# A change to a kernel

A Trainium2 kernel in Tile for eight cores. Each change is traced through the code before it is run; then its result is given, and at the end why.

## The inputs

From the reference program:

~~~python
kernel_name = 'mk_seq_postln_d1_jaxref_r8_c03fac'
~~~

The reference program's inputs, by name, type and shape, before any split over the cores:

~~~text
L0_attn_x: bfloat16 [1, 2048, 128]
L0_attn_Wq: bfloat16 [128, 128]
L0_attn_Wk: bfloat16 [128, 128]
L0_attn_Wv: bfloat16 [128, 256]
L0_attn_Wg: bfloat16 [128, 256]
L0_attn_Wgk1: bfloat16 [128, 16]
L0_attn_Wgk2: bfloat16 [16, 128]
L0_attn_bgk2: bfloat16 [128]
L0_attn_Wo: bfloat16 [256, 128]
L0_attn_g_norm_weight: bfloat16 [64]
L0_ffn_Wr: bfloat16 [128, 8]
L0_ffn_br: bfloat16 [8]
L0_ffn_W1: bfloat16 [8, 128, 512]
L0_ffn_b1: bfloat16 [8, 512]
L0_ffn_W2: bfloat16 [8, 512, 128]
L0_ffn_b2: bfloat16 [8, 128]
~~~

## The kernel

This version passes the check below.

~~~python
import concourse.bass as bass
from concourse import mybir
from concourse.masks import make_identity
ACT = mybir.ActivationFunctionType
OP = mybir.AluOpType
BF = mybir.dt.bfloat16
F32 = mybir.dt.float32
U16 = mybir.dt.uint16
ET = mybir.EngineType
def input_shard_spec():
    return {"L0_attn_x": (None, ("core_a", "core_b", "hbm"), None)}
def kernel(tc, ins, outs):
    nc = tc.nc
    PE, DV, SC, GP, SY = nc.tensor, nc.vector, nc.scalar, nc.gpsimd, nc.sync
    x, out = ins["L0_attn_x"], outs[0]
    def sync_dep(frm, to, why):
        tc.add_manual_dep(frm.ins, to.ins.name, mybir.DependencyInfo(mybir.DependencyClass.Sync, mybir.DependencyReason.DATA), reason=why)
    with tc.sbuf_pool(name="sb", bufs=1) as sb, tc.sbuf_pool(name="wk", bufs=4) as wk, tc.psum_pool(name="psd", bufs=1) as psd, tc.psum_pool(name="ps", bufs=7) as psp:
        def T(shape, dt, name):
            return sb.tile(shape, dt, name=name)
        def PS(shape, dt=F32, name="p"):
            return psp.tile(shape, dt, name=name, tag="ps")
        SC.preload_act_table_set("natural_log_exp_and_others")
        xn = T([128, 2, 128], BF, "xn")
        SY.dma_start(out=xn[:], in_=x[0].rearrange("(p t) d -> p t d", t=2))
        wg1 = T([128, 16], BF, "wg1")
        SC.dma_start(out=wg1[:], in_=ins["L0_attn_Wgk1"][:, :])
        wg2 = T([17, 128], BF, "wg2")
        SY.dma_start(out=wg2[0:16, :], in_=ins["L0_attn_Wgk2"][:, :])
        SC.dma_start(out=wg2[16:17, :], in_=ins["L0_attn_bgk2"][:].unsqueeze(0))
        wkv = T([128, 384], BF, "wkv")
        SY.dma_start(out=wkv[:, 0:128], in_=ins["L0_attn_Wk"][:, :])
        SY.dma_start(out=wkv[:, 128:384], in_=ins["L0_attn_Wv"][:, :])
        wq = T([128, 128], BF, "wq")
        SY.dma_start(out=wq[:], in_=ins["L0_attn_Wq"][:, :])
        wg = T([128, 256], BF, "wg")
        SY.dma_start(out=wg[:], in_=ins["L0_attn_Wg"][:, :])
        wo = T([128, 2, 128], BF, "wo")
        SY.dma_start(out=wo[:], in_=ins["L0_attn_Wo"].rearrange("(j p) d -> p j d", p=128))
        w1 = T([128, 8, 512], BF, "w1")
        w2 = T([128, 8, 4, 128], BF, "w2")
        w1d = ins["L0_ffn_W1"].rearrange("e d h -> d e h")
        w2d = ins["L0_ffn_W2"].rearrange("e (p c) d -> p e c d", c=4)
        SY.dma_start(out=w1[:, 0:4], in_=w1d[:, 0:4])
        gw = T([128, 1], BF, "gw")
        for j in range(2):
            SY.dma_start(out=gw[64 * j:64 * j + 64, :], in_=ins["L0_attn_g_norm_weight"][:].unsqueeze(1))
        wr = T([128, 8], BF, "wr")
        SY.dma_start(out=wr[:], in_=ins["L0_ffn_Wr"][:, :])
        br = T([128, 8], BF, "br")
        SY.dma_start(out=br[:], in_=ins["L0_ffn_br"][:].unsqueeze(0).broadcast_to([128, 8]))
        b1 = T([128, 8, 4], BF, "b1")
        SY.dma_start(out=b1[:], in_=ins["L0_ffn_b1"].rearrange("e (p c) -> p e c", c=4))
        b2 = T([8, 128], BF, "b2")
        SY.dma_start(out=b2[:], in_=ins["L0_ffn_b2"][:, :])
        late = [SY.dma_start(out=w2[:, 0:4], in_=w2d[:, 0:4]),
                SY.dma_start(out=w1[:, 4:8], in_=w1d[:, 4:8]),
                SY.dma_start(out=w2[:, 4:8], in_=w2d[:, 4:8])]
        idb = T([128, 128], BF, "idb")
        U = T([128, 128], BF, "U")
        nlst, lst = T([128, 128], BF, "nlst"), T([128, 128], BF, "lst")
        nones, ones = T([128, 128], BF, "nones"), T([128, 128], BF, "ones")
        r1 = T([17, 256], BF, "r1")
        hm = T([128, 4, 64], BF, "hm")
        cm = T([128, 8, 4, 16], BF, "cm")
        at = [T([128, 8, 4, 16], BF, f"at{t}") for t in range(2)]
        one1 = T([1, 128], F32, "one1")
        big = T([1, 16], F32, "big")
        lt8, st8 = T([8, 8], F32, "lt8"), T([8, 8], F32, "st8")
        eps, f40 = T([128, 1], F32, "eps"), T([128, 1], F32, "f40")
        bo = T([128, 128], BF, "bo")
        io8 = T([128, 8], F32, "io8")
        wos = T([128, 2, 128], BF, "wos")
        MA = T([128, 512], BF, "MA")
        MB = T([128, 4, 128], BF, "MB")
        MAk = MA[:, 0:256].rearrange("p (i j) -> p i j", i=4)
        zd = T([128, 512], BF, "zd")
        pdum = psd.tile([128, 512], F32, name="pdum")
        msgt = T([1, 128], F32, "msgt")
        msg = T([128, 64], BF, "msg")
        evt = T([8, 128], F32, "evt")
        every = T([128, 8, 64], BF, "every")
        def tril(m, op, val, pat, base=0, mul=1):
            GP.memset(m[:], val)
            GP.affine_select(out=m[:], in_=m[:], pattern=pat, compare_op=op, fill=0.0, base=base, channel_multiplier=mul)
        def warm(*ns):
            for n in ns:
                PE.matmul(pdum[:, 0:n], lhsT=zd[:, 0:128], rhs=zd[:, 0:n], start=True, stop=True)
        def exp16(o, i):
            SC.activation(o, i, ACT.Exp, scale=-1.0 / 16)
        def mb_cols(i):
            n = 16 * (i + 5)
            DV.tensor_tensor(MB[:, i, 0:n], U[:, 16 * i + 71:16 * i + 72].broadcast_to([128, n]), U[:, 0:n], OP.subtract)
        with tc.manual_schedule(engines={ET.PE, ET.Activation, ET.DVE, ET.Pool}):
            make_identity(nc, idb[:])
            tril(U, OP.is_ge, 1.0, [[1, 128]], mul=-1)
            GP.memset(r1[:], 1.0)
            tril(nlst, OP.is_gt, -1.0, [[-1, 128]])
            GP.memset(nones[:], -1.0)
            tril(lst, OP.is_gt, 1.0, [[-1, 128]])
            GP.memset(ones[:], 1.0)
            GP.memset(hm[:], 0.0)
            for h in range(4):
                GP.memset(hm[32 * h:32 * h + 32, h, :], 1.0)
            tril(cm, OP.is_ge, 1.0, [[16, 8], [0, 4], [1, 16]], mul=-1)
            GP.memset(one1[:], 1.0)
            GP.memset(big[:, 0:8], 0.0)
            GP.memset(big[:, 8:16], 1.0e6)
            tril(lt8, OP.is_gt, 1.0, [[-1, 8]])
            tril(st8, OP.is_gt, 1.0, [[1, 8]], mul=-1)
            GP.memset(eps[:], 1e-5)
            GP.memset(f40[:], 40.0)
            DV.memset(zd[:], 0.0)
            DV.memset(MA[:, 0:256], 0.0)
            DV.memset(MB[:], 0.0)
            for t in range(2):
                DV.memset(at[t][:], 0.0)
            for i in range(3):
                mb_cols(i)
            warm(512, 512, 512, 256)
            px = [PS([128, 128], BF, name=f"px{t}") for t in range(2)]
            for t in range(2):
                PE.transpose(px[t][:], xn[:, t, :], idb[:])
            warm(128, 128, 128, 64)
            xt = T([128, 128, 2], BF, "xt")
            xtf = xt[:].rearrange("d p t -> d (p t)")
            DV.tensor_copy(xt[:, :, 0], px[0][:])
            SC.copy(xt[:, :, 1], px[1][:])
            pr = [PS([16, 128], name=f"pr{b}") for b in range(2)]
            for b in range(2):
                PE.matmul(pr[b][:], lhsT=wg1[:], rhs=xtf[:, 128 * b:128 * b + 128], start=True, stop=True)
            warm(128, 128, 128, 64)
            mb_cols(3)
            DV.tensor_copy(MA[:, 384:512], U[:])
            DV.tensor_copy(r1[0:16, 0:128], pr[0][:])
            SC.copy(r1[0:16, 128:256], pr[1][:])
            pz = PS([128, 2, 128], name="pz")
            for b in range(2):
                PE.matmul(pz[:, b, :], lhsT=r1[:, 128 * b:128 * b + 128], rhs=wg2[:], start=True, stop=True)
            for i in range(4):
                n = 16 * (i + 1)
                DV.tensor_tensor(MAk[:, i, 0:n], U[:, 16 * i + 7:16 * i + 8].broadcast_to([128, n]), U[:, 0:n], OP.subtract)
            DV.tensor_tensor(MA[:, 256:384].rearrange("p (i j) -> p i j", i=8), U[:].rearrange("p (i j) -> p i j", i=8),
                             U[:, 7::16].unsqueeze(2).broadcast_to([128, 8, 16]), OP.subtract)
            za = T([128, 2, 128], F32, "za")
            zab = T([128, 2, 128], BF, "zab")
            zm = T([128, 2, 128], BF, "zm")
            SC.activation(za[:], pz[:], ACT.Abs)
            SC.activation(za[:], za[:], ACT.Exp, scale=-1.0)
            SC.activation(zab[:], za[:], ACT.Ln, bias=1.0)
            DV.tensor_scalar(zm[:], pz[:], -160.0, 0.0, OP.max, OP.min)
            pkv = [PS([128, 384], name=f"pkv{b}") for b in range(2)]
            kv = T([128, 2, 384], BF, "kv")
            for b in range(2):
                PE.matmul(pkv[b][:], lhsT=xtf[:, 128 * b:128 * b + 128], rhs=wkv[:], start=True, stop=True)
            DV.tensor_copy(kv[:, 0, :], pkv[0][:])
            prv = PS([128, 2, 128], name="prv")
            prv2 = PS([128, 128], name="prv2")
            def sums(src, l, o, last):
                kw = dict(start=False, stop=last, skip_group_check=True)
                PE.matmul(prv[:, 0, :], lhsT=l[:], rhs=src[:, 0, :], **kw)
                PE.matmul(prv[:, 1, :], lhsT=l[:], rhs=src[:, 1, :], **kw)
                PE.matmul(prv[:, 0, :], lhsT=o[:], rhs=src[:, 1, :], **kw)
            PE.matmul(prv[:].rearrange("p a b -> p (a b)"), lhsT=zd[:, 0:128], rhs=zd[:, 0:256], start=True, stop=True)
            pk = PS([128, 256], name="pk")
            PE.matmul(pk[:], lhsT=wkv[:, 0:128], rhs=xtf, start=True, stop=True)
            sums(zm, nlst, nones, False)
            PE.matmul(prv2[:], lhsT=nlst[:], rhs=zm[:, 0, :], start=True, stop=False)
            sums(zab, lst, ones, True)
            PE.matmul(prv2[:], lhsT=lst[:], rhs=zab[:, 0, :], start=False, stop=True)
            sp = T([128, 2, 128], BF, "sp")
            DV.tensor_tensor(sp[:], zab[:], zm[:], OP.subtract)
            SC.copy(kv[:, 1, :], pkv[1][:])
            ptot = PS([1, 128], name="ptot")
            for b in range(2):
                PE.matmul(ptot[:], lhsT=ones[:, 0:1], rhs=sp[:, b, :], start=(b == 0), stop=(b == 1))
            erv = T([128, 3, 128], BF, "erv")
            exp16(erv[:, 0:2, :], prv[:])
            kr = T([128, 3, 128], BF, "kr")
            kt = T([128, 256], BF, "kt")
            qs = T([128, 256], BF, "qs")
            SCL = 32.0 ** -0.5
            DV.tensor_copy(kt[:], pk[:])
            def mm_M(t, part):
                p = PS([128, 512], name=f"pM{t}{part}")
                PE.matmul(p[:], lhsT=sp[:, t, :], rhs=(MB[:].rearrange("p a b -> p (a b)") if part else MA[:]), start=True, stop=True)
                return p
            pq = PS([128, 256], name="pq")
            PE.matmul(pq[:], lhsT=wq[:], rhs=xtf, start=True, stop=True)
            pM00 = mm_M(0, 0)
            DV.tensor_copy(msgt[:], ptot[:])
            DV.tensor_tensor(kr[:, 0:2, :], erv[:, 0:2, :], kv[:, :, 0:128], OP.mult)
            pS = PS([128, 64], name="pS")
            for b in range(2):
                for h in range(4):
                    PE.matmul(pS[32 * h:32 * h + 32, :], lhsT=kr[:, b, 32 * h:32 * h + 32], rhs=kv[:, b, 128 + 64 * h:192 + 64 * h],
                              start=(b == 0), stop=(b == 1), tile_position=(0, 32 * h))
            pM01 = mm_M(0, 1)
            DV.tensor_scalar(qs[:], pq[:], SCL, None, OP.mult)
            DV.tensor_copy(msg[:], pS[:])
            with tc.collective(replica_groups=[list(range(8))], shared_outs=[evt[:], every[:]], sems=2) as cc:
                s0, s1 = cc.sems
                inc0 = cc.remote_dma_broadcast_einops(evt[:], msgt[:], remote_sem=s0, repeat="R p f -> S (R p) f")
                inc1 = cc.remote_dma_broadcast_einops(every[:], msg[:], remote_sem=s1, repeat="R p f -> S p R f")
                cc.wait_inc(s0, inc0, acquire=[evt[:]])
                cc.wait_inc(s1, inc1, acquire=[every[:]])
            GP.memset(bo[:], 0.0)
            GP.memset(bo[0:64, 0:64], 1.0 / 64)
            GP.memset(bo[64:128, 64:128], 1.0 / 64)
            GP.iota(io8[:], pattern=[[1, 8]], base=0, channel_multiplier=0, allow_small_or_imprecise_dtypes=True)
            eA = [T([128, 512], BF, f"eA{t}") for t in range(2)]
            eB = [T([128, 4, 128], BF, f"eB{t}") for t in range(2)]
            qh = [T([128, 8, 16], BF, f"qh{t}") for t in range(2)]
            qbd = [T([128, 8, 4, 16], BF, f"qbd{t}") for t in range(2)]
            khe = [T([128, 4, 64], BF, f"khe{t}") for t in range(2)]
            kho = [T([128, 4, 128], BF, f"kho{t}") for t in range(2)]
            stb = T([128, 4, 64], BF, "stb")
            qi = T([128, 128], BF, "qi")
            qc = T([128, 256], BF, "qc")
            po = [PS([128, 2, 128], name=f"po{t}") for t in range(2)]
            def ex(t, p0, p1):
                exp16(eA[t][:], p0[:])
                exp16(eB[t][:].rearrange("p a b -> p (a b)"), p1[:])
            def qk(t):
                tk = slice(128 * t, 128 * t + 128)
                DV.tensor_tensor(qh[t][:].rearrange("p a b -> p (a b)"), qs[:, tk], eA[t][:, 256:384], OP.mult)
                (DV if t == 0 else GP).tensor_tensor(qbd[t][:], qh[t][:].unsqueeze(2).broadcast_to([128, 8, 4, 16]), hm[:, :, 0:16].unsqueeze(1).broadcast_to([128, 8, 4, 16]), OP.mult)
                DV.tensor_tensor(khe[t][:], eA[t][:, 0:256].rearrange("p (i j) -> p i j", i=4), kt[:, 128 * t:128 * t + 64].unsqueeze(1).broadcast_to([128, 4, 64]), OP.mult)
                DV.tensor_tensor(kho[t][:], eB[t][:], kt[:, tk].unsqueeze(1).broadcast_to([128, 4, 128]), OP.mult)
            def scores(t):
                pe_, po_ = PS([64, 4, 4, 16], name=f"pate{t}"), PS([128, 4, 4, 16], name=f"pato{t}")
                for i in range(4):
                    PE.matmul(pe_[:, i], lhsT=khe[t][:, i, :], rhs=qbd[t][:, i], start=True, stop=True)
                for i in range(4):
                    PE.matmul(po_[:, i], lhsT=kho[t][:, i, :], rhs=qbd[t][:, 4 + i], start=True, stop=True)
                return pe_, po_
            def intra(b):
                for t in range(2):
                    for h in range(4):
                        h0 = 64 * (h % 2)
                        PE.matmul(po[t][h0:h0 + 64, h // 2, 64 * b:64 * b + 64], lhsT=kv[:, b, 128 + 64 * h:192 + 64 * h],
                                  rhs=at[b][:, :, h, t::2], start=False, stop=False, skip_group_check=True)
            ex(0, pM00, pM01)
            exp16(erv[:, 2, :], prv2[:])
            qk(0)
            DV.tensor_tensor(qc[:, 0:128], qs[:, 0:128], eA[0][:, 384:512], OP.mult)
            pM10 = mm_M(1, 0)
            pM11 = mm_M(1, 1)
            ex(1, pM10, pM11)
            DV.tensor_tensor(kr[:, 2, :], erv[:, 2, :], kv[:, 0, 0:128], OP.mult)
            pats0 = scores(0)
            pP = PS([128, 64], name="pP")
            for h in range(4):
                PE.matmul(pP[32 * h:32 * h + 32, :], lhsT=kr[:, 2, 32 * h:32 * h + 32], rhs=kv[:, 0, 128 + 64 * h:192 + 64 * h],
                          start=True, stop=True, tile_position=(0, 32 * h))
            for t in range(2):
                PE.matmul(po[t][:].rearrange("p a b -> p (a b)"), lhsT=zd[:, 0:128], rhs=zd[:, 0:256], start=True, stop=True)
            pg = PS([128, 2, 256], name="pg")
            for j in range(2):
                PE.matmul(pg[:, j, :], lhsT=wg[:, 128 * j:128 * j + 128], rhs=xtf, start=True, stop=True)
            pid = DV.partition_id()
            tri = T([8, 8], F32, "tri")
            bigr = T([1, 8], F32, "bigr")
            DV.tensor_tensor(tri[:], lt8[:], st8[:, bass.ds(pid, 1)].broadcast_to([8, 8]), OP.mult)
            DV.tensor_copy(bigr[:], big[:, bass.ds(8 - pid, 8)])
            DV.copy_predicated(at[0][0:64, 0:4], cm[0:64, 0:4].bitcast(U16), pats0[0][:])
            DV.copy_predicated(at[0][:, 4:8], cm[:, 4:8].bitcast(U16), pats0[1][:])
            pw = PS([128, 8], name="pw")
            PE.matmul(pw[:], lhsT=one1[:], rhs=bigr[:], start=True, stop=False)
            PE.matmul(pw[:], lhsT=evt[:], rhs=tri[:], start=False, stop=True)
            ws = T([128, 8], BF, "ws")
            exp16(ws[:], pw[:])
            dg = T([128, 8, 128], BF, "dg")
            GP.affine_select(out=dg[:], in_=ws[:].unsqueeze(2).broadcast_to([128, 8, 128]), pattern=[[0, 8], [-1, 128]], compare_op=OP.is_equal, fill=0.0, base=0, channel_multiplier=1)
            sg = T([128, 2, 256], F32, "sg")
            sgb = T([128, 2, 256], BF, "sgb")
            gt = T([128, 2, 256], BF, "gt")
            SC.activation(sg[:], pg[:], ACT.Relu, bias=f40[:])
            SC.activation(sg[:], sg[:], ACT.Exp, scale=-1.0, bias=f40[:])
            SC.activation(sg[:], sg[:], ACT.Ln, bias=1.0)
            SC.activation(sgb[:], sg[:], ACT.Exp, scale=-1.0)
            DV.tensor_scalar(wos[:], wo[:], gw[:], None, OP.mult)
            qk(1)
            intra(0)
            pats1 = scores(1)
            DV.tensor_tensor(stb[:], pP[:].unsqueeze(1).broadcast_to([128, 4, 64]), hm[:], OP.mult)
            DV.tensor_tensor(qi[:], qs[:, 128:256], eA[1][:, 384:512], OP.mult)
            DV.tensor_scalar(qc[:, 128:256], qi[:], eA[0][:, 511:512], None, OP.mult)
            DV.copy_predicated(at[1][0:64, 0:4], cm[0:64, 0:4].bitcast(U16), pats1[0][:])
            DV.copy_predicated(at[1][:, 4:8], cm[:, 4:8].bitcast(U16), pats1[1][:])
            intra(1)
            for t in range(2):
                for j in range(2):
                    PE.matmul(po[t][:, j, 64:128], lhsT=stb[:, 2 * j:2 * j + 2, :].rearrange("p a b -> p (a b)"), rhs=qi[:, t::2], start=False, stop=False, skip_group_check=True)
            DV.tensor_tensor(gt[:], sgb[:], pg[:], OP.mult)
            psi = PS([128, 64], name="psi")
            for s in range(8):
                PE.matmul(psi[:], lhsT=dg[:, s, :], rhs=every[:, s, :], start=(s == 0), stop=(s == 7))
            sin = T([128, 4, 64], BF, "sin")
            got = DV.tensor_tensor(sin[:], psi[:].unsqueeze(1).broadcast_to([128, 4, 64]), hm[:], OP.mult)
            for t in range(2):
                for j in range(2):
                    PE.matmul(po[t][:, j, :], lhsT=sin[:, 2 * j:2 * j + 2, :].rearrange("p a b -> p (a b)"), rhs=qc[:, t::2], start=False, stop=True, skip_group_check=True)
            for d in late:
                sync_dep(d, got, "weights behind the state exchange")
            gtt = gt[:].rearrange("p j (n t) -> p t j n", t=2)
            sq = [T([128, 2, 128], BF, f"sq{t}") for t in range(2)]
            og = [T([128, 2, 128], BF, f"og{t}") for t in range(2)]
            of = [T([128, 2, 128], BF, f"of{t}") for t in range(2)]
            rl = [T([128, 256], F32, f"rl{t}") for t in range(2)]
            rs = [T([128, 2, 128], BF, f"rs{t}") for t in range(2)]
            pms = [PS([128, 256], name=f"pms{t}") for t in range(2)]
            pa = [PS([128, 128], name=f"pa{t}") for t in range(2)]
            px1 = [PS([128, 2, 128], BF, name=f"px1{t}") for t in range(2)]
            x1 = T([128, 2, 128], F32, "x1")
            x1n = T([128, 2, 128], BF, "x1n")
            x1l = T([128, 2, 128], BF, "x1l")
            x1b = T([128, 2, 128], BF, "x1b")
            x1lt = T([128, 2, 128], BF, "x1lt")
            st6 = T([128, 2, 6], F32, "st6")
            mv = T([128, 2, 2], F32, "mv")
            rr = T([128, 2], F32, "rr")
            SC.activation(sq[0][:], po[0][:], ACT.Square)
            SC.activation(sq[1][:], po[1][:], ACT.Square)
            DV.tensor_tensor(og[0][:], gtt[:, 0], po[0][:], OP.mult)
            DV.tensor_tensor(og[1][:], gtt[:, 1], po[1][:], OP.mult)
            for t in range(2):
                PE.matmul(pms[t][:], lhsT=bo[:], rhs=sq[t][:].rearrange("p a b -> p (a b)"), start=True, stop=True)
                PE.matmul(pa[t][:], lhsT=idb[:], rhs=xn[:, t, :], start=True, stop=False)
            warm(512, 256)
            for t in range(2):
                SC.activation(rl[t][:], pms[t][:], ACT.Ln, bias=eps[:])
                SC.activation(rs[t][:].rearrange("p a b -> p (a b)"), rl[t][:], ACT.Exp, scale=-0.5)
                DV.tensor_tensor(of[t][:], og[t][:], rs[t][:], OP.mult)
                for j in range(2):
                    PE.matmul(pa[t][:], lhsT=of[t][:, j, :], rhs=wos[:, j, :], start=False, stop=(j == 1))
                warm(512, 256)
            for t in range(2):
                DV.bn_stats(st6[:, t, :], pa[t][:])
                DV.bn_aggr(mv[:, t, :], st6[:, t, :])
                SC.activation(rr[:, t:t + 1], mv[:, t, 1:2], ACT.Ln, bias=eps[:])
                SC.activation(rr[:, t:t + 1], rr[:, t:t + 1], ACT.Exp, scale=-0.5)
            for t in range(2):
                DV.tensor_scalar(x1n[:, t, :], pa[t][:], mv[:, t, 0:1], rr[:, t:t + 1], OP.subtract, OP.mult)
                PE.transpose(px1[t][:, 0, :], x1n[:, t, :], idb[:])
                if t == 0:
                    SC.copy(x1b[:, t, :], px1[t][:, 0, :])
                else:
                    DV.tensor_copy(x1b[:, t, :], px1[t][:, 0, :])
                warm(256, 256)
            for t in range(2):
                DV.tensor_scalar(x1[:, t, :], pa[t][:], mv[:, t, 0:1], rr[:, t:t + 1], OP.subtract, OP.mult)
                GP.tensor_tensor(x1l[:, t, :], x1[:, t, :], x1n[:, t, :], OP.subtract)
            x1bf = x1b[:].rearrange("p a b -> p (a b)")
            scr = T([128, 2, 8], F32, "scr")
            mx = T([128, 2, 8], F32, "mx")
            ix = T([128, 2, 8], mybir.dt.uint32, "ix")
            ixf = T([128, 2, 2], F32, "ixf")
            ww = T([128, 2, 2], F32, "ww")
            ed = T([128, 2], F32, "ed")
            we = T([128, 2, 8], F32, "we")
            wt2 = T([128, 2, 8], F32, "wt2")
            web = T([128, 2, 8], BF, "web")
            wtb = T([8, 2, 128], BF, "wtb")
            acc = T([128, 2, 128], F32, "acc")
            hb = [None] * 8
            py = [None] * 8
            psc = [None]
            def ffn1(e, dve=()):
                hb[e] = wk.tile([128, 4, 256], BF, name="hb")
                for c2 in range(2):
                    ph = PS([128, 2, 256], name="ph")
                    for k2 in range(2):
                        PE.matmul(ph[:, k2, :], lhsT=w1[:, e, 2 * c2 + k2::4], rhs=x1bf, start=True, stop=True)
                    for k2 in range(2):
                        c = 2 * c2 + k2
                        if c2 in dve:
                            DV.tensor_scalar(hb[e][:, c, :], ph[:, k2, :], b1[:, e, c:c + 1], 0.0, OP.add, OP.max)
                        else:
                            SC.activation(hb[e][:, c, :], ph[:, k2, :], ACT.Relu, bias=b1[:, e, c:c + 1])
            def ffn2(e):
                py[e] = PS([128, 2, 128], name="py")
                for t in range(2):
                    for c in range(4):
                        PE.matmul(py[e][:, t, :], lhsT=hb[e][:, c, 128 * t:128 * t + 128], rhs=w2[:, e, c, :], start=(c == 0), stop=(c == 3))
            def comb(e):
                for t in range(2):
                    DV.scalar_tensor_tensor(acc[:, t, :], py[e][:, t, :], we[:, t, e:e + 1], acc[:, t, :], OP.mult, OP.add)
            def router_scores():
                psc[0] = PS([128, 2, 8], name="psc")
                for t in range(2):
                    PE.transpose(px1[t][:, 1, :], x1l[:, t, :], idb[:])
                    DV.tensor_copy(x1lt[:, t, :], px1[t][:, 1, :])
                for t in range(2):
                    PE.matmul(psc[0][:, t, :], lhsT=x1b[:, t, :], rhs=wr[:], start=True, stop=False)
                    PE.matmul(psc[0][:, t, :], lhsT=x1lt[:, t, :], rhs=wr[:], start=False, stop=True)
            def router_pick():
                DV.tensor_tensor(scr[:], psc[0][:], br[:].unsqueeze(1).broadcast_to([128, 2, 8]), OP.add)
                for t in range(2):
                    DV.max(mx[:, t, :], scr[:, t, :])
                    DV.max_index(ix[:, t, :], mx[:, t, :], scr[:, t, :])
                DV.tensor_tensor(ed[:], mx[:, :, 1], mx[:, :, 0], OP.subtract)
                SC.activation(ed[:], ed[:], ACT.Exp)
                DV.tensor_copy(ixf[:], ix[:, :, 0:2])
                DV.tensor_scalar(ww[:, :, 0], ed[:], 1.0, None, OP.add)
                DV.reciprocal(ww[:, :, 0], ww[:, :, 0])
                DV.tensor_tensor(ww[:, :, 1], ed[:], ww[:, :, 0], OP.mult)
                for k, w_ in ((0, we), (1, wt2)):
                    DV.tensor_tensor(w_[:], io8[:].unsqueeze(1).broadcast_to([128, 2, 8]), ixf[:, :, k:k + 1].broadcast_to([128, 2, 8]), OP.is_equal)
                    DV.tensor_tensor(w_[:], w_[:], ww[:, :, k:k + 1].broadcast_to([128, 2, 8]), OP.mult)
                DV.tensor_tensor(we[:], we[:], wt2[:], OP.add)
                DV.tensor_copy(web[:], we[:])
            def bias2():
                pwt = PS([8, 2, 128], BF, name="pwt")
                for t in range(2):
                    PE.transpose(pwt[:, t, :], web[:, t, :], idb[:])
                DV.tensor_copy(wtb[:], pwt[:])
                pb2 = PS([128, 2, 128], name="pb2")
                for t in range(2):
                    PE.matmul(pb2[:, t, :], lhsT=wtb[:, t, :], rhs=b2[:], start=True, stop=True)
                DV.tensor_tensor(acc[:], x1[:], pb2[:], OP.add)
            fin = T([128, 256], BF, "fin")
            st62 = T([128, 2, 6], F32, "st62")
            mv2 = T([128, 2, 2], F32, "mv2")
            rr2 = T([128, 2], F32, "rr2")
            ffn1(0, (1,))
            router_scores()
            ffn1(1)
            router_pick()
            ffn1(2)
            ffn2(0)
            bias2()
            comb(0)
            ffn2(1)
            for e in range(3, 8):
                ffn1(e, (1,) if e % 2 else ())
                ffn2(e - 1)
                comb(e - 2)
            ffn2(7)
            comb(6)
            for t in range(2):
                DV.scalar_tensor_tensor(acc[:, t, :], py[7][:, t, :], we[:, t, 7:8], acc[:, t, :], OP.mult, OP.add)
                DV.bn_stats(st62[:, t, :], acc[:, t, :])
            for t in range(2):
                DV.bn_aggr(mv2[:, t, :], st62[:, t, :])
            SC.activation(rr2[:], mv2[:, :, 1], ACT.Ln, bias=eps[:])
            SC.activation(rr2[:], rr2[:], ACT.Exp, scale=-0.5)
            for t in range(2):
                DV.tensor_scalar(fin[:, 128 * t:128 * t + 128], acc[:, t, :], mv2[:, t, 0:1], rr2[:, t:t + 1], OP.subtract, OP.mult)
        ev = [T([128, 1024], BF, f"ev{i}") for i in range(2)]
        with tc.collective(replica_groups=[list(range(8))], shared_outs=[ev[0][:], ev[1][:]], sems=2) as cc:
            for i in range(2):
                inc = cc.remote_dma_broadcast_einops(ev[i][:], fin[64 * i:64 * i + 64, :], remote_sem=cc.sems[i], repeat="R (a b) f -> S (R a) (b f)", sizes={"b": 4})
                cc.wait_inc(cc.sems[i], inc, acquire=[ev[i][:]])
        od = out[0].rearrange("(r i a b t) d -> i r a (b t d)", r=8, i=2, a=16, b=4)
        for i in range(2):
            SY.dma_start(out=od[i], in_=ev[i][:])
~~~

## The check

Each version is built for the chip and then run in the instruction-level simulator with its race detector on. The run must end, and the outputs must be finite and agree with the reference within bounds. A version can fail by a data race, a semaphore race, a deadlock, NaN or inf, wrong values, a read of memory that it has not written, or a refusal by the build. The simulator fills memory that was never written with NaN and refuses most reads of bytes that still belong to an earlier tile. Tile gives a tile its slot at its first write; tiles of one tag take their slots in the order in which the code first writes them, while other ready work may be reordered; a deadlock over slots is found when the kernel is built.

## Change 1, to the kernel above

~~~diff
--- before.py
+++ after.py
@@ -168,6 +168,9 @@
             PE.matmul(prv2[:], lhsT=nlst[:], rhs=zm[:, 0, :], start=True, stop=False)
             sums(zab, lst, ones, True)
             PE.matmul(prv2[:], lhsT=lst[:], rhs=zab[:, 0, :], start=False, stop=True)
+            pid = DV.partition_id()
+            tri = T([8, 8], F32, "tri")
+            bigr = T([1, 8], F32, "bigr")
             sp = T([128, 2, 128], BF, "sp")
             DV.tensor_tensor(sp[:], zab[:], zm[:], OP.subtract)
             SC.copy(kv[:, 1, :], pkv[1][:])
@@ -181,6 +184,8 @@
             qs = T([128, 256], BF, "qs")
             SCL = 32.0 ** -0.5
             DV.tensor_copy(kt[:], pk[:])
+            DV.tensor_tensor(tri[:], lt8[:], st8[:, bass.ds(pid, 1)].broadcast_to([8, 8]), OP.mult)
+            DV.tensor_copy(bigr[:], big[:, bass.ds(8 - pid, 8)])
             def mm_M(t, part):
                 p = PS([128, 512], name=f"pM{t}{part}")
                 PE.matmul(p[:], lhsT=sp[:, t, :], rhs=(MB[:].rearrange("p a b -> p (a b)") if part else MA[:]), start=True, stop=True)
@@ -221,12 +226,13 @@
             def ex(t, p0, p1):
                 exp16(eA[t][:], p0[:])
                 exp16(eB[t][:].rearrange("p a b -> p (a b)"), p1[:])
-            def qk(t):
-                tk = slice(128 * t, 128 * t + 128)
-                DV.tensor_tensor(qh[t][:].rearrange("p a b -> p (a b)"), qs[:, tk], eA[t][:, 256:384], OP.mult)
-                (DV if t == 0 else GP).tensor_tensor(qbd[t][:], qh[t][:].unsqueeze(2).broadcast_to([128, 8, 4, 16]), hm[:, :, 0:16].unsqueeze(1).broadcast_to([128, 8, 4, 16]), OP.mult)
+            def q_hat(t):
+                DV.tensor_tensor(qh[t][:].rearrange("p a b -> p (a b)"), qs[:, 128 * t:128 * t + 128], eA[t][:, 256:384], OP.mult)
+            def q_bd(t, eng):
+                eng.tensor_tensor(qbd[t][:], qh[t][:].unsqueeze(2).broadcast_to([128, 8, 4, 16]), hm[:, :, 0:16].unsqueeze(1).broadcast_to([128, 8, 4, 16]), OP.mult)
+            def k_hat(t):
                 DV.tensor_tensor(khe[t][:], eA[t][:, 0:256].rearrange("p (i j) -> p i j", i=4), kt[:, 128 * t:128 * t + 64].unsqueeze(1).broadcast_to([128, 4, 64]), OP.mult)
-                DV.tensor_tensor(kho[t][:], eB[t][:], kt[:, tk].unsqueeze(1).broadcast_to([128, 4, 128]), OP.mult)
+                DV.tensor_tensor(kho[t][:], eB[t][:], kt[:, 128 * t:128 * t + 128].unsqueeze(1).broadcast_to([128, 4, 128]), OP.mult)
             def scores(t):
                 pe_, po_ = PS([64, 4, 4, 16], name=f"pate{t}"), PS([128, 4, 4, 16], name=f"pato{t}")
                 for i in range(4):
@@ -240,67 +246,70 @@
                         h0 = 64 * (h % 2)
                         PE.matmul(po[t][h0:h0 + 64, h // 2, 64 * b:64 * b + 64], lhsT=kv[:, b, 128 + 64 * h:192 + 64 * h],
                                   rhs=at[b][:, :, h, t::2], start=False, stop=False, skip_group_check=True)
+            def select(t, pats):
+                DV.copy_predicated(at[t][0:64, 0:4], cm[0:64, 0:4].bitcast(U16), pats[0][:])
+                DV.copy_predicated(at[t][:, 4:8], cm[:, 4:8].bitcast(U16), pats[1][:])
             ex(0, pM00, pM01)
             exp16(erv[:, 2, :], prv2[:])
-            qk(0)
-            DV.tensor_tensor(qc[:, 0:128], qs[:, 0:128], eA[0][:, 384:512], OP.mult)
             pM10 = mm_M(1, 0)
             pM11 = mm_M(1, 1)
             ex(1, pM10, pM11)
+            q_hat(0)
+            DV.tensor_scalar(wos[:], wo[:], gw[:], None, OP.mult)
+            q_bd(0, DV)
+            k_hat(0)
+            q_hat(1)
+            q_bd(1, GP)
             DV.tensor_tensor(kr[:, 2, :], erv[:, 2, :], kv[:, 0, 0:128], OP.mult)
             pats0 = scores(0)
+            k_hat(1)
             pP = PS([128, 64], name="pP")
             for h in range(4):
                 PE.matmul(pP[32 * h:32 * h + 32, :], lhsT=kr[:, 2, 32 * h:32 * h + 32], rhs=kv[:, 0, 128 + 64 * h:192 + 64 * h],
                           start=True, stop=True, tile_position=(0, 32 * h))
-            for t in range(2):
-                PE.matmul(po[t][:].rearrange("p a b -> p (a b)"), lhsT=zd[:, 0:128], rhs=zd[:, 0:256], start=True, stop=True)
             pg = PS([128, 2, 256], name="pg")
             for j in range(2):
                 PE.matmul(pg[:, j, :], lhsT=wg[:, 128 * j:128 * j + 128], rhs=xtf, start=True, stop=True)
-            pid = DV.partition_id()
-            tri = T([8, 8], F32, "tri")
-            bigr = T([1, 8], F32, "bigr")
-            DV.tensor_tensor(tri[:], lt8[:], st8[:, bass.ds(pid, 1)].broadcast_to([8, 8]), OP.mult)
-            DV.tensor_copy(bigr[:], big[:, bass.ds(8 - pid, 8)])
-            DV.copy_predicated(at[0][0:64, 0:4], cm[0:64, 0:4].bitcast(U16), pats0[0][:])
-            DV.copy_predicated(at[0][:, 4:8], cm[:, 4:8].bitcast(U16), pats0[1][:])
             pw = PS([128, 8], name="pw")
             PE.matmul(pw[:], lhsT=one1[:], rhs=bigr[:], start=True, stop=False)
             PE.matmul(pw[:], lhsT=evt[:], rhs=tri[:], start=False, stop=True)
             ws = T([128, 8], BF, "ws")
-            exp16(ws[:], pw[:])
             dg = T([128, 8, 128], BF, "dg")
             GP.affine_select(out=dg[:], in_=ws[:].unsqueeze(2).broadcast_to([128, 8, 128]), pattern=[[0, 8], [-1, 128]], compare_op=OP.is_equal, fill=0.0, base=0, channel_multiplier=1)
+            for t in range(2):
+                PE.matmul(po[t][:].rearrange("p a b -> p (a b)"), lhsT=zd[:, 0:128], rhs=zd[:, 0:256], start=True, stop=True)
             sg = T([128, 2, 256], F32, "sg")
             sgb = T([128, 2, 256], BF, "sgb")
             gt = T([128, 2, 256], BF, "gt")
             SC.activation(sg[:], pg[:], ACT.Relu, bias=f40[:])
+            exp16(ws[:], pw[:])
             SC.activation(sg[:], sg[:], ACT.Exp, scale=-1.0, bias=f40[:])
             SC.activation(sg[:], sg[:], ACT.Ln, bias=1.0)
             SC.activation(sgb[:], sg[:], ACT.Exp, scale=-1.0)
-            DV.tensor_scalar(wos[:], wo[:], gw[:], None, OP.mult)
-            qk(1)
+            select(0, pats0)
+            warm(512)
+            pats1 = scores(1)
             intra(0)
-            pats1 = scores(1)
+            DV.tensor_tensor(qc[:, 0:128], qs[:, 0:128], eA[0][:, 384:512], OP.mult)
+            DV.tensor_tensor(qi[:], qs[:, 128:256], eA[1][:, 384:512], OP.mult)
             DV.tensor_tensor(stb[:], pP[:].unsqueeze(1).broadcast_to([128, 4, 64]), hm[:], OP.mult)
-            DV.tensor_tensor(qi[:], qs[:, 128:256], eA[1][:, 384:512], OP.mult)
-            DV.tensor_scalar(qc[:, 128:256], qi[:], eA[0][:, 511:512], None, OP.mult)
-            DV.copy_predicated(at[1][0:64, 0:4], cm[0:64, 0:4].bitcast(U16), pats1[0][:])
-            DV.copy_predicated(at[1][:, 4:8], cm[:, 4:8].bitcast(U16), pats1[1][:])
-            intra(1)
+            select(1, pats1)
+            warm(512)
             for t in range(2):
                 for j in range(2):
                     PE.matmul(po[t][:, j, 64:128], lhsT=stb[:, 2 * j:2 * j + 2, :].rearrange("p a b -> p (a b)"), rhs=qi[:, t::2], start=False, stop=False, skip_group_check=True)
-            DV.tensor_tensor(gt[:], sgb[:], pg[:], OP.mult)
+            DV.tensor_scalar(qc[:, 128:256], qi[:], eA[0][:, 511:512], None, OP.mult)
             psi = PS([128, 64], name="psi")
             for s in range(8):
-                PE.matmul(psi[:], lhsT=dg[:, s, :], rhs=every[:, s, :], start=(s == 0), stop=(s == 7))
+                got = PE.matmul(psi[:], lhsT=dg[:, s, :], rhs=every[:, s, :], start=(s == 0), stop=(s == 7))
+            intra(1)
             sin = T([128, 4, 64], BF, "sin")
-            got = DV.tensor_tensor(sin[:], psi[:].unsqueeze(1).broadcast_to([128, 4, 64]), hm[:], OP.mult)
+            DV.tensor_tensor(sin[:], psi[:].unsqueeze(1).broadcast_to([128, 4, 64]), hm[:], OP.mult)
+            DV.tensor_tensor(gt[:], sgb[:], pg[:], OP.mult)
             for t in range(2):
                 for j in range(2):
                     PE.matmul(po[t][:, j, :], lhsT=sin[:, 2 * j:2 * j + 2, :].rearrange("p a b -> p (a b)"), rhs=qc[:, t::2], start=False, stop=True, skip_group_check=True)
+            warm(512)
             for d in late:
                 sync_dep(d, got, "weights behind the state exchange")
             gtt = gt[:].rearrange("p j (n t) -> p t j n", t=2)
@@ -326,15 +335,19 @@
             DV.tensor_tensor(og[1][:], gtt[:, 1], po[1][:], OP.mult)
             for t in range(2):
                 PE.matmul(pms[t][:], lhsT=bo[:], rhs=sq[t][:].rearrange("p a b -> p (a b)"), start=True, stop=True)
+            for t in range(2):
                 PE.matmul(pa[t][:], lhsT=idb[:], rhs=xn[:, t, :], start=True, stop=False)
             warm(512, 256)
             for t in range(2):
                 SC.activation(rl[t][:], pms[t][:], ACT.Ln, bias=eps[:])
+            for t in range(2):
                 SC.activation(rs[t][:].rearrange("p a b -> p (a b)"), rl[t][:], ACT.Exp, scale=-0.5)
                 DV.tensor_tensor(of[t][:], og[t][:], rs[t][:], OP.mult)
                 for j in range(2):
                     PE.matmul(pa[t][:], lhsT=of[t][:, j, :], rhs=wos[:, j, :], start=False, stop=(j == 1))
-                warm(512, 256)
+                if t == 0:
+                    warm(256)
+            warm(512, 512)
             for t in range(2):
                 DV.bn_stats(st6[:, t, :], pa[t][:])
                 DV.bn_aggr(mv[:, t, :], st6[:, t, :])
@@ -342,15 +355,15 @@
                 SC.activation(rr[:, t:t + 1], rr[:, t:t + 1], ACT.Exp, scale=-0.5)
             for t in range(2):
                 DV.tensor_scalar(x1n[:, t, :], pa[t][:], mv[:, t, 0:1], rr[:, t:t + 1], OP.subtract, OP.mult)
+                DV.tensor_scalar(x1[:, t, :], pa[t][:], mv[:, t, 0:1], rr[:, t:t + 1], OP.subtract, OP.mult)
+                GP.tensor_tensor(x1l[:, t, :], x1[:, t, :], x1n[:, t, :], OP.subtract)
                 PE.transpose(px1[t][:, 0, :], x1n[:, t, :], idb[:])
                 if t == 0:
                     SC.copy(x1b[:, t, :], px1[t][:, 0, :])
+                    warm(256, 256)
                 else:
                     DV.tensor_copy(x1b[:, t, :], px1[t][:, 0, :])
-                warm(256, 256)
-            for t in range(2):
-                DV.tensor_scalar(x1[:, t, :], pa[t][:], mv[:, t, 0:1], rr[:, t:t + 1], OP.subtract, OP.mult)
-                GP.tensor_tensor(x1l[:, t, :], x1[:, t, :], x1n[:, t, :], OP.subtract)
+            warm(256)
             x1bf = x1b[:].rearrange("p a b -> p (a b)")
             scr = T([128, 2, 8], F32, "scr")
             mx = T([128, 2, 8], F32, "mx")
@@ -383,9 +396,14 @@
                 for t in range(2):
                     for c in range(4):
                         PE.matmul(py[e][:, t, :], lhsT=hb[e][:, c, 128 * t:128 * t + 128], rhs=w2[:, e, c, :], start=(c == 0), stop=(c == 3))
-            def comb(e):
-                for t in range(2):
-                    DV.scalar_tensor_tensor(acc[:, t, :], py[e][:, t, :], we[:, t, e:e + 1], acc[:, t, :], OP.mult, OP.add)
+            ty = [None] * 8
+            pacc = PS([128, 256], name="pacc")
+            paccv = pacc[:].rearrange("p (t d) -> p t d", t=2)
+            def scale(e):
+                ty[e] = wk.tile([128, 2, 128], BF, name="ty")
+                DV.tensor_tensor(ty[e][:], py[e][:], we[:, :, e:e + 1].broadcast_to([128, 2, 128]), OP.mult)
+            def add(e):
+                PE.matmul(pacc[:], lhsT=idb[:], rhs=ty[e][:].rearrange("p t d -> p (t d)"), start=False, stop=True, skip_group_check=True)
             def router_scores():
                 psc[0] = PS([128, 2, 8], name="psc")
                 for t in range(2):
@@ -415,29 +433,39 @@
                 for t in range(2):
                     PE.transpose(pwt[:, t, :], web[:, t, :], idb[:])
                 DV.tensor_copy(wtb[:], pwt[:])
-                pb2 = PS([128, 2, 128], name="pb2")
-                for t in range(2):
-                    PE.matmul(pb2[:, t, :], lhsT=wtb[:, t, :], rhs=b2[:], start=True, stop=True)
-                DV.tensor_tensor(acc[:], x1[:], pb2[:], OP.add)
+                for t in range(2):
+                    PE.matmul(paccv[:, t, :], lhsT=wtb[:, t, :], rhs=b2[:], start=False, stop=True, skip_group_check=True)
+            def resid():
+                PE.matmul(pacc[:], lhsT=idb[:], rhs=x1n[:].rearrange("p t d -> p (t d)"), start=True, stop=True)
+                PE.matmul(pacc[:], lhsT=idb[:], rhs=x1l[:].rearrange("p t d -> p (t d)"), start=False, stop=True, skip_group_check=True)
             fin = T([128, 256], BF, "fin")
             st62 = T([128, 2, 6], F32, "st62")
             mv2 = T([128, 2, 2], F32, "mv2")
             rr2 = T([128, 2], F32, "rr2")
             ffn1(0, (1,))
+            ffn1(1)
             router_scores()
-            ffn1(1)
+            resid()
+            ffn1(2)
             router_pick()
-            ffn1(2)
             ffn2(0)
+            ffn2(1)
+            ffn1(3, (1,))
+            scale(0)
+            scale(1)
             bias2()
-            comb(0)
-            ffn2(1)
-            for e in range(3, 8):
-                ffn1(e, (1,) if e % 2 else ())
-                ffn2(e - 1)
-                comb(e - 2)
+            add(0)
+            add(1)
+            for e in range(4, 8):
+                ffn1(e, (1,))
+                ffn2(e - 2)
+                scale(e - 2)
+                add(e - 2)
+            ffn2(6)
+            scale(6)
             ffn2(7)
-            comb(6)
+            add(6)
+            SC.copy(acc[:], paccv)
             for t in range(2):
                 DV.scalar_tensor_tensor(acc[:, t, :], py[7][:, t, :], we[:, t, 7:8], acc[:, t, :], OP.mult, OP.add)
                 DV.bn_stats(st62[:, t, :], acc[:, t, :])
~~~

### Trace

**Step 1. The diff by hunk.**
- H1: `pid`, `tri`, `bigr` are created after the `prv2` matmuls.
- H2: the two DVE ops that fill `tri` and `bigr` follow `kt`.
- H3: `qk` becomes `q_hat`, `q_bd`, `k_hat`. No shape changes.
- H4: the middle section is reordered: `select` is new; the zeroing of `po`, the `wos` op, `scores(1)`, `intra(1)`, `exp16(ws[:], pw[:])` and `gt` move; `got` becomes the last `psi` matmul; `warm` calls are added.
- H5, H6: loops are split, `warm` calls change, `x1` and `x1l` are computed earlier.
- H7: `comb` gives way to `scale` and `add`, with tag `ty` in `wk` (bufs=4) and `pacc` in tag `ps`.
- H8: `bias2` accumulates into `pacc`; `resid` is new; the expert order changes; `SC.copy(acc[:], paccv)` fills `acc`.

**Step 2. H1 and H2: are the sources written, and is the index in range?** `lt8`, `st8` and `big` are written by GP at the head of the block, so the writers precede the moved reads. For `pid` 0, `bass.ds(8 - pid, 8)` covers columns 8..15 of 16; for 7 it covers 1..8. `st8[:, pid]` stays within 0..7. `tri` and `bigr` are read only by the later `pw` matmuls. Nothing is wrong here.

**Step 3. H3: operands of the split helpers.** `q_hat(0)` needs `qs` and `eA[0]`; `ex(0, pM00, pM01)` comes first. `q_hat(1)` and `k_hat(1)` need `eA[1]` and `eB[1]`; `ex(1, pM10, pM11)` is also earlier. `q_bd(1, GP)` reads `qh[1]` and `hm`, both SBUF, which GpSimd may touch. `scores(0)` follows `q_bd(0, DV)` and `k_hat(0)`; `scores(1)` follows `q_bd(1, GP)` and `k_hat(1)`. Every read has a preceding writer.

**Step 4. H4: slots of tag `ps`, seven.** In order of first write: `pM10`, `pM11`, `pate0`, `pato0`, `pP`, `pg`, `pw`, `po0`, `po1`, `pate1`, `pato1`, `psi`. The two `pM` tiles are freed by `ex(1)`. At `po1` the live set is `pate0`, `pato0`, `pP`, `pg`, `pw`, `po0`, `po1`, exactly seven. `pate1` and `pato1` need `select(0, pats0)`, which on DVE waits for `scores(0)`. That leaves `psi`, which needs a slot from `pw` (its reader is `exp16(ws...)`) or from the tiles that `stb` and `select(1)` read. By counts alone there is no cycle, provided the reader of `pw` can itself run.

**Step 5. The reader of `pw`: where does `ws` get its value?** The lines after the change, in trace order, are:
- `ws = T([128, 8], BF, "ws")`
- `dg = T([128, 8, 128], BF, "dg")`
- `GP.affine_select(out=dg[:], in_=ws[:].unsqueeze(2).broadcast_to([128, 8, 128]), ...)`
- the two `po` zeroing matmuls, then `sg`, `sgb`, `gt` created
- `SC.activation(sg[:], pg[:], ACT.Relu, bias=f40[:])`
- `exp16(ws[:], pw[:])`

In the passing version `exp16(ws[:], pw[:])` stood between `ws = T(...)` and `dg = T(...)`. The diff removes it there and adds it after the Relu, while the `GP.affine_select` line is unchanged context. Thus the only read of `ws` now precedes its only write.

**Step 6. Could another line write `ws` earlier?** The name `ws` is defined once. `wos` is a different tile, and no memset touches `ws`. `sb` has `bufs=1` and `ws` its own name, so no earlier tile of that name has left data there.

**Step 7. Could scheduling put the activation first?** Tile derives its dependencies from the order of tracing. A read followed by a write to the same bytes gives a write-after-read edge, so the activation must wait for the `affine_select`, never the reverse. Independent work may be reordered, but these two are tied in the wrong direction. GP and ACT are also in the `manual_schedule` set. The slot rule makes it worse: a tile gets its slot at its first write, and here the read comes before any write, so `ws` has no owned and written bytes when it is read. No schedule makes the read legal.

**Step 8. What would follow if the read were let through?** The simulator holds NaN in unwritten bytes. `dg` would carry it on its diagonal, `psi` would take it through `lhsT=dg[:, s, :]`, and then `sin`, `po` and every output. The first event remains the read of `ws`, before any NaN reaches an output.

**Step 9. H4, the rest.** `po` is still zeroed with `start=True` before `intra(0)`, so its `has_written` bits are set, and later matmuls without start add; the Trainium skill states this per quadrant and column in its PSUM page. `got` as the `s == 7` matmul depends on `dg` and `every`, neither of which needs the late weights, so no cycle arises there. `intra(1)` follows `select(1, pats1)`. `gt` follows `sgb` and precedes `og`.

**Step 10. H5 and H6.** `pa[t]` starts with `xn` and closes at `j == 1`; the two tiles occupy separate banks. `x1l` is written from `x1` and `x1n`, all SBUF on GP, after both DVE writers.

**Step 11. H7 and H8.** `resid()` opens `pacc` with `start=True` over 256 columns; `x1l`, `bias2` and `add(0..6)` accumulate, and expert 7 enters through the DVE op. `paccv[:, t, :]` maps to columns 128t..128t+127. `scale` takes one PSUM input, `py[e]`, and SBUF `we`, which is legal. `hb[4]` reuses the slot of `hb[0]` after `ffn2(0)`, and `hb[7]` that of `hb[3]` after `ffn2(3)` in the e=5 trip. `ty[4]` follows `add(0)`. `pacc`, `py0`, `py1`, two `ph` and `psc` make six slots, and `pwt` fits. These close.

**Step 12. Weighing.** One fault stands, and it is certain on every schedule: `GP.affine_select` reads `ws` before `exp16(ws[:], pw[:])` has written it. The forecast is a read of never-written memory. Lesser possibilities are that it surfaces as NaN, or as a scheduling refusal because the slot is only given at the write that waits for the read.

Verdict before the run: it reads memory that it has not written, or goes out of bounds (chance of passing: 3 in 100).

### Result

The version read memory that it had not written, or went out of bounds.

~~~text
concourse.bass_interp.WorkerFailure: Worker process crashed during simulation: 1 (exit code 1), 2 (exit code 1), 3 (exit code 1), 5 (exit code 1), 6 (exit code 1), 7 (exit code 1), 8 (exit code 1)
Worker 1 raised RuntimeError: Attempt to read data for sbuf tensor ws_373 (id: 74) accessed memory that's uninitialized
(The other workers' errors are in this exception's `raised`, and on stderr.)
~~~

## Trying a fix

Step 5 found this fault. The message's sbuf tensor ws_373 is the tile `ws`, and the uninitialized read that worker 1 reports is the `GP.affine_select` into `dg`. Moving that reader behind `exp16(ws[:], pw[:])` keeps the exponential after the Relu, as the change intended.

~~~diff
--- before.py
+++ after.py
@@ -276,5 +276,4 @@
             ws = T([128, 8], BF, "ws")
             dg = T([128, 8, 128], BF, "dg")
-            GP.affine_select(out=dg[:], in_=ws[:].unsqueeze(2).broadcast_to([128, 8, 128]), pattern=[[0, 8], [-1, 128]], compare_op=OP.is_equal, fill=0.0, base=0, channel_multiplier=1)
             for t in range(2):
                 PE.matmul(po[t][:].rearrange("p a b -> p (a b)"), lhsT=zd[:, 0:128], rhs=zd[:, 0:256], start=True, stop=True)
@@ -284,4 +283,5 @@
             SC.activation(sg[:], pg[:], ACT.Relu, bias=f40[:])
             exp16(ws[:], pw[:])
+            GP.affine_select(out=dg[:], in_=ws[:].unsqueeze(2).broadcast_to([128, 8, 128]), pattern=[[0, 8], [-1, 128]], compare_op=OP.is_equal, fill=0.0, base=0, channel_multiplier=1)
             SC.activation(sg[:], sg[:], ACT.Exp, scale=-1.0, bias=f40[:])
             SC.activation(sg[:], sg[:], ACT.Ln, bias=1.0)
~~~

The write of `ws` now precedes its read, and `dg` is still filled before the `psi` matmuls. No tile is added. `psi` can take the slot of `pw`, whose reader waits only for the Relu on `pg` and the two `pw` matmuls, so no slot cycle appears. The remaining risk is a second fault in the reordered tail or the `pacc` accumulation; a recount found seven slots sufficient there. Chance of passing: 89 in 100.

The patched version passed the check.

The pass confirms that the patch cures the fault: `dg` is now built from a written `ws`, and no second fault showed behind it; it was not run on a chip. No order is added beyond the write that the select needs, and nothing of the change is given up. Moving `exp16(ws[:], pw[:])` back above the select should also mend it by the code, but would undo a line of the change. The pass does not prove any other hunk alone.

## Why change 1 failed

The deciding rule comes from the code order: a read needs an earlier writer in the code, because Tile makes a write traced after a read wait for that read. Before the change the exponential stood above the select, which made the edge a write followed by its read.

A chip would be harmed too: the select would build `dg` from stale bytes, and the `psi` matmuls would weight the exchanged states with them. Not run.

The trace in hindsight. Step 5 decided it, by setting the moved exponential against the unmoved select; steps 6 and 7 closed the escapes.

Step 9 holds on `got`: `sync_dep(d, got, "weights behind the state exchange")` puts the late loads behind `got`, and neither `dg` nor `every` is made from those weights, so there is no cycle; the patched version keeps this edge and passes.

The failing run settles that the build accepts the read, so step 12's scheduling refusal did not occur. Step 4's count of seven live tiles is right, and the slot for `psi`, which it left conditional on the reader of `pw`, is settled by the patched version's pass.

To carry over. When a reordering moves the only write of a tile past other lines, find that tile's first read in the new code order. An unmoved reader left above the write reads unwritten bytes, since Tile orders the write after it.
